# A change to a kernel

A Trainium2 kernel in Tile for eight cores. Each change is traced through the code before it is run; then its result is given, and at the end why.

## The inputs

From the reference program:

~~~python
kernel_name = 'mk_prb_d1_jaxref_r8_5c60a5'
~~~

The reference program's inputs, by name, type and shape, before any split over the cores:

~~~text
L0_attn_x: bfloat16 [16, 256, 128]
L0_attn_Wq: bfloat16 [128, 128]
L0_attn_bq: bfloat16 [128]
L0_attn_Wk: bfloat16 [128, 128]
L0_attn_bk: bfloat16 [128]
L0_attn_Wv: bfloat16 [128, 128]
L0_attn_bv: bfloat16 [128]
L0_attn_Wo: bfloat16 [128, 128]
L0_attn_bo: bfloat16 [128]
L0_attn_R: bfloat16 [8, 8]
L0_ffn_router_w: bfloat16 [8, 128]
L0_ffn_w1: bfloat16 [8, 512, 128]
L0_ffn_b1: bfloat16 [8, 512]
L0_ffn_w2: bfloat16 [8, 128, 512]
L0_ffn_b2: bfloat16 [8, 128]
~~~

## The kernel

This version passes the check below.

~~~python
import math
from concourse import bass, mybir
BF = mybir.dt.bfloat16
F32 = mybir.dt.float32
U32 = mybir.dt.uint32
AF = mybir.ActivationFunctionType
ALU = mybir.AluOpType
AX = mybir.AxisListType
ET = mybir.EngineType
E, NT, C = 8, 4, 128
MESH = ("core_a", "core_b", "hbm")
AG = "R p f -> S p R f"
def input_shard_spec():
    return {
        "L0_attn_x": (MESH, None, None),
        "L0_ffn_w1": (MESH, None, None),
        "L0_ffn_b1": (MESH, None),
        "L0_ffn_w2": (MESH, None, None),
    }
def kernel(tc, ins, outs):
    nc = tc.nc
    with tc.sbuf_pool(name="const", bufs=1) as cp, tc.sbuf_pool(name="work", bufs=1) as wp, \
            tc.sbuf_pool(name="hp", bufs=14) as hp, tc.sbuf_pool(name="tmpp", bufs=3) as tmpp, tc.tile_pool(name="dp", bufs=1, space=bass.MemoryType.DRAM) as dp, \
            tc.psum_pool(name="at", bufs=2) as atp, tc.psum_pool(name="hq", bufs=4) as hqp, \
            tc.psum_pool(name="yp", bufs=2) as yp:
        with tc.manual_schedule(engines={ET.PE, ET.Activation, ET.DVE, ET.Pool, ET.SP}):
            body(tc, nc, ins, outs, cp, wp, hp, tmpp, dp, atp, hqp, yp)
def body(tc, nc, ins, outs, cp, wp, hp, tmpp, dp, atp, hqp, yp):
    x = ins["L0_attn_x"]
    W = [ins["L0_attn_W" + s] for s in "qkvo"]
    bq, bk, bv, bo = (ins["L0_attn_b" + s] for s in "qkvo")
    R = ins["L0_attn_R"]
    rw = ins["L0_ffn_router_w"]
    w1, b1, w2, b2 = (ins["L0_ffn_" + s] for s in ("w1", "b1", "w2", "b2"))
    out = outs[0]
    D = C - 1
    nc.scalar.preload_act_table_set("natural_log_exp_and_others")
    x_sb = cp.tile([128, NT, C], BF, name="x_sb")
    w1n = cp.tile([128, 4, C], BF, name="w1n")
    w2n = cp.tile([128, 512], BF, name="w2n")
    wn = cp.tile([128, 4, C], BF, name="wn")
    b1n = cp.tile([128, 4], BF, name="b1n")
    rw_sb = cp.tile([E, C], BF, name="rw_sb")
    w1f = cp.tile([128, 4, C], BF, name="w1f")
    wf = cp.tile([128, 3, C], BF, name="wf")
    bG = cp.tile([128, C], BF, name="bG")
    rr = cp.tile([128, 8], BF, name="rr")
    nc.sync.dma_start(out=x_sb[:, 0:2, :], in_=x[0, :, :].rearrange("(p j) c -> p j c", j=2))
    nc.scalar.dma_start(out=w1n[:], in_=w1[0, :, :].rearrange("(p j) c -> p j c", j=4))
    nc.sync.dma_start(out=x_sb[:, 2:4, :], in_=x[1, :, :].rearrange("(j p) c -> p j c", j=2))
    nc.scalar.dma_start(out=wn[:, 0, :], in_=W[0][:, :])
    nc.sync.dma_start(out=wn[:, 2, :], in_=W[2][:, :])
    nc.scalar.dma_start(out=wn[:, 1, :], in_=W[1][:, :])
    nc.sync.dma_start(out=w2n[:], in_=w2[0, :, :])
    nc.scalar.dma_start(out=rr[:], in_=R[:, :].rearrange("(o d) m -> o d m", o=1).broadcast_to([16, 8, 8]))
    nc.sync.dma_start(out=rw_sb[:], in_=rw[:, :])
    nc.sync.dma_start(out=wn[:, 3, :], in_=W[3][:, :])
    ones = cp.tile([128, 128], BF, name="ones")
    nc.vector.memset(ones[:], 1.0)
    ident = cp.tile([128, 128], BF, name="ident")
    nc.gpsimd.affine_select(out=ident[:], in_=ones[:], compare_op=ALU.is_equal, fill=0.0, base=0, pattern=[[-1, 128]], channel_multiplier=1)
    nc.gpsimd.dma_start(out=b1n[:], in_=b1[0, :].rearrange("(p j) -> p j", j=4))
    bqkv = cp.tile([128, 3], BF, name="bqkv")
    for k, bb in enumerate((bq, bk, bv)):
        nc.gpsimd.dma_start(out=bqkv[:, k:k + 1], in_=bb[:].rearrange("(p o) -> p o", o=1))
    warm = cp.tile([128, 512], BF, name="warm")
    nc.vector.memset(warm[:], 1.0)
    eps = cp.tile([128, 1], F32, name="eps")
    nc.vector.memset(eps[:], 1e-5)
    eps8 = cp.tile([128, 1], F32, name="eps8")
    nc.vector.memset(eps8[:], 1e-8)
    xn = wp.tile([128, NT, C], BF, name="xn")
    nc.vector.memset(xn[:, :, D:C], 1.0)
    gateb = wp.tile([128, NT, C], BF, name="gateb")
    nc.vector.memset(gateb[:], 0.0)
    nc.vector.memset(gateb[:, :, 32:33], 1.0)
    nc.vector.memset(bG[:], 0.0)
    nc.sync.dma_start(out=bG[0:8, :], in_=b2[:, :])
    nc.sync.dma_start(out=bG[32:33, :], in_=bo[:].rearrange("(o c) -> o c", o=1))
    w1o = wp.tile([128, 512], BF, name="w1o")
    w2o = wp.tile([128, 512], BF, name="w2o")
    w1a = wp.tile([128, E, 512], BF, name="w1a")
    w2a = wp.tile([128, E, 512], BF, name="w2a")
    every0 = wp.tile([128, 8, 256], BF, name="every0")
    every2 = dp.tile([8, 128, 128], BF, name="every2")
    every3 = dp.tile([8, 128, 128], BF, name="every3")
    with tc.collective(replica_groups=[list(range(8))], shared_outs=[w1a[:], w2a[:], every0[:], every2[:], every3[:]], sems=5) as cc:
        bd = cp.tile([128, 16, 8], BF, name="bd")
        nc.gpsimd.affine_select(out=bd[:], in_=ones[:].rearrange("p (h m) -> p h m", m=8), compare_op=ALU.is_ge, fill=0.0, base=0, pattern=[[-8, 16], [0, 8]], channel_multiplier=1)
        nc.gpsimd.affine_select(out=bd[:], in_=bd[:], compare_op=ALU.is_ge, fill=0.0, base=7, pattern=[[8, 16], [0, 8]], channel_multiplier=-1)
        bdf = bd[:].rearrange("p h m -> p (h m)")
        bdneg = cp.tile([128, 128], BF, name="bdneg")
        nc.vector.tensor_scalar(bdneg[:], bdf, -0.5, None, ALU.mult)
        def warmup(n, cols=512):
            ps = atp.tile([128, 512], F32, name="wps", tag="at")
            for _ in range(n):
                nc.tensor.matmul(ps[:, 0:cols], lhsT=ones[:], rhs=warm[:, 0:cols], start=True, stop=True)
        warmup(4)
        def tr(ps, srcs, at=0):
            for i, s in enumerate(srcs):
                nc.tensor.transpose(ps[:, at + i * 128:at + (i + 1) * 128], s, ident[:])
        def tps(pool, tag):
            return pool.tile([128, 1024], BF, name="tps", tag=tag)
        xT = wp.tile([128, 512], BF, name="xT")
        xnT = wp.tile([128, 512], BF, name="xnT")
        psx = tps(hqp, "h")
        tr(psx, [x_sb[:, t, :] for t in range(NT)])
        st = wp.tile([128, NT, 6], F32, name="st")
        mv = wp.tile([128, NT, 2], F32, name="mv")
        rstd = wp.tile([128, NT, 1], F32, name="rstd")
        lnv = wp.tile([128, NT, 1], F32, name="lnv")
        warmup(3, 128)
        for t in range(2):
            nc.vector.bn_stats(st[:, t, :], x_sb[:, t, :])
        nc.vector.tensor_tensor(w1f[:, 0:2, 0:D], w1n[:, 0:2, D:C].broadcast_to([128, 2, D]), w1n[:, 0:2, 0:D], ALU.subtract)
        nc.vector.tensor_scalar(w1f[:, :, D:C], b1n[:].rearrange("p (j o) -> p j o", o=1), -1.0, None, ALU.mult)
        for j in (2, 3):
            nc.scalar.activation(w1f[:, j, 0:D], w1n[:, j, 0:D], AF.Identity, bias=w1n[:, j, D:C], scale=-1.0)
        ps1 = [tps(hqp, "h"), tps(hqp, "h")]
        for k in range(2):
            tr(ps1[k], [w1f[:, 2 * k + j, :] for j in range(2)])
            nc.scalar.copy(w1o[:, k * 256:(k + 1) * 256], ps1[k][:, 0:256])
        warmup(6, 128)
        for t in range(2, 4):
            nc.vector.bn_stats(st[:, t, :], x_sb[:, t, :])
        for t in range(NT):
            nc.vector.bn_aggr(mv[:, t, :], st[:, t, :])
        nc.scalar.activation(lnv[:], mv[:, :, 1:2], AF.Ln, bias=eps[:])
        nc.scalar.activation(rstd[:], lnv[:], AF.Exp, scale=-0.5)
        nc.scalar.copy(xT[:], psx[:, 0:512])
        def gather(k, dst, src, pat=AG):
            inc = cc.remote_dma_broadcast_einops(dst, src, remote_sem=cc.sems[k], repeat=pat)
            cc.wait_inc(cc.sems[k], inc, acquire=[dst])
        gather(0, w1a[:], w1o[:])
        nc.vector.tensor_tensor(wf[:, :, 0:D], wn[:, 0:3, 0:D], wn[:, 0:3, D:C].broadcast_to([128, 3, D]), ALU.subtract)
        nc.vector.tensor_copy(wf[:, :, D:C], bqkv[:].rearrange("p (k o) -> p k o", o=1))
        for t in range(NT):
            (nc.vector if t < 3 else nc.gpsimd).tensor_scalar(xn[:, t, 0:D], x_sb[:, t, 0:D], mv[:, t, 0:1], rstd[:, t, :], ALU.subtract, ALU.mult)
        bdr = cp.tile([128, 16, 8], BF, name="bdr")
        nc.gpsimd.tensor_mul(bdr[:], bd[:], rr[:].rearrange("p (o m) -> p o m", o=1).broadcast_to([128, 16, 8]))
        bdrf = bdr[:].rearrange("p h m -> p (h m)")
        wT = cp.tile([128, 520], BF, name="wT")
        ps5 = tps(atp, "at")
        nc.tensor.transpose(ps5[:, 512:520], rw_sb[:], ident[0:8, 0:8])
        tr(ps5, [wf[:, 1, :], wf[:, 0, :], wf[:, 2, :], wn[:, 3, :]])
        nc.scalar.copy(wT[:], ps5[:, 0:520])
        wkT, wqT, wvT, woT, rwT = (wT[:, a:b] for a, b in ((0, 128), (128, 256), (256, 384), (384, 512), (512, 520)))
        w2v = w2n[:].rearrange("c (p j) -> c j p", j=4)
        ps2 = tps(hqp, "h")
        tr(ps2, [w2v[:, j, :] for j in range(4)])
        nc.scalar.copy(w2o[:], ps2[:, 0:512])
        gather(1, w2a[:], w2o[:])
        isq = 1.0 / math.sqrt(8.0)
        wR = cp.tile([128, 2, 128], BF, name="wR")
        wrp = hqp.tile([128, 512], F32, name="wrp", tag="h")
        ps4 = tps(atp, "at")
        warmup(8, 128)
        for t in range(2):
            tr(ps4, [xn[:, t, :]], t * 128)
        nc.vector.tensor_copy(xnT[:, 0:256], ps4[:, 0:256])
        for k in range(2):
            nc.tensor.matmul(wrp[:, k * 128:(k + 1) * 128], lhsT=wf[:, k, :], rhs=bdrf, start=True, stop=True)
        ps4 = tps(hqp, "h")
        for t in range(2, 4):
            tr(ps4, [xn[:, t, :]], t * 128)
        nc.vector.tensor_copy(xnT[:, 256:512], ps4[:, 256:512])
        nc.vector.tensor_scalar(wR[:].rearrange("p a b -> p (a b)"), wrp[:, 0:256], isq, None, ALU.mult)
        lgs = wp.tile([128, NT + 1, E], F32, name="lgs")
        lg = hqp.tile([128, 512], F32, name="lg", tag="h")
        for t in range(NT):
            nc.tensor.matmul(lg[:, t * 8:t * 8 + 8], lhsT=xT[:, t * 128:(t + 1) * 128], rhs=rwT, start=True, stop=True)
        nc.tensor.matmul(lg[:, 32:40], lhsT=ones[:], rhs=rwT, start=True, stop=True)
        nc.vector.tensor_copy(lgs[:].rearrange("p t e -> p (t e)"), lg[:, 0:40])
        def square(nm, wt):
            ps = atp.tile([128, 512], F32, name="ps" + nm, tag="at")
            nc.tensor.matmul(ps[:], lhsT=wt, rhs=xnT[:], start=True, stop=True)
            t2 = wp.tile([128, 512], BF, name="t2" + nm)
            nc.scalar.activation(t2[:], ps[:], AF.Square, scale=isq)
            return t2
        t2k = square("k", wkT)
        t2q = square("q", wqT)
        vv = wp.tile([128, NT, C], BF, name="vv")
        vps = hqp.tile([128, 512], F32, name="vps", tag="h")
        for t in range(NT):
            sl = slice(t * 128, (t + 1) * 128)
            nc.tensor.matmul(vps[:, sl], lhsT=xnT[:, sl], rhs=wvT, start=True, stop=True)
        nc.vector.tensor_copy(vv[:].rearrange("p t c -> p (t c)"), vps[:])
        bc = [128, NT, E]
        lo = wp.tile([128, NT, E], F32, name="lo")
        nc.gpsimd.tensor_tensor(lo[:], lgs[:, NT:NT + 1, :].broadcast_to(bc), mv[:, :, 0:1].broadcast_to(bc), ALU.mult)
        nc.gpsimd.tensor_tensor(lo[:], lgs[:, 0:NT, :], lo[:], ALU.subtract)
        nc.gpsimd.tensor_tensor(lo[:], lo[:], rstd[:].broadcast_to(bc), ALU.mult)
        iota8 = cp.tile([128, NT, 2, E], U32, name="iota8")
        nc.gpsimd.iota(iota8[:].rearrange("p t k e -> p (t k) e"), pattern=[[0, 2 * NT], [1, E]], base=0, channel_multiplier=0)
        ak = atp.tile([128, 512], F32, name="ak", tag="at")
        for t in range(NT):
            sl = slice(t * 128, (t + 1) * 128)
            nc.tensor.matmul(ak[:, sl], lhsT=xnT[:, sl], rhs=wR[:, 1, :], start=True, stop=False)
            nc.tensor.matmul(ak[:, sl], lhsT=t2k[:, sl], rhs=bdneg[:], start=False, stop=True)
        kp = wp.tile([128, 512], BF, name="kp")
        nc.scalar.activation(kp[:], ak[:], AF.Exp)
        aq = atp.tile([128, 512], F32, name="aq", tag="at")
        nc.tensor.matmul(aq[:], lhsT=wR[:, 0, :], rhs=xnT[:], start=True, stop=False)
        nc.tensor.matmul(aq[:], lhsT=bdneg[:], rhs=t2q[:], start=False, stop=True)
        qp = wp.tile([128, 512], BF, name="qp")
        nc.scalar.activation(qp[:], aq[:], AF.Exp)
        top = wp.tile([128, NT, 8], F32, name="top")
        tix = wp.tile([128, NT, 8], U32, name="tix")
        for t in range(NT):
            nc.vector.max(top[:, t, :], lo[:, t, :])
        for t in range(NT):
            nc.vector.max_index(tix[:, t, :], top[:, t, :], lo[:, t, :])
        pe_ = wp.tile([128, NT, E], F32, name="pe_")
        nc.gpsimd.tensor_tensor(pe_[:], lo[:], top[:, :, 0:1].broadcast_to(bc), ALU.subtract)
        nc.scalar.activation(pe_[:], pe_[:], AF.Exp)
        msk2 = wp.tile([128, NT, 2, E], F32, name="msk2")
        nc.vector.tensor_tensor(msk2[:], iota8[:], tix[:, :, 0:2].rearrange("p t (k o) -> p t k o", o=1).broadcast_to([128, NT, 2, E]), ALU.is_equal)
        msk = wp.tile([128, NT, E], F32, name="msk")
        nc.gpsimd.tensor_tensor(msk[:], msk2[:, :, 0, :], msk2[:, :, 1, :], ALU.add)
        hs, ys = {}, {}
        gate = wp.tile([128, NT, E], F32, name="gate")
        acc = wp.tile([128, NT, C], F32, name="acc")
        mine = wp.tile([128, NT, C], BF, name="mine")
        def hunit(e, t, eng):
            ps = hqp.tile([128, 512], F32, name="hps", tag="h")
            for j in range(4):
                js = slice(j * 128, (j + 1) * 128)
                nc.tensor.matmul(ps[:, js], lhsT=w1a[:, e, js], rhs=xnT[:, t * 128:(t + 1) * 128], start=True, stop=True)
            h = hp.tile([128, 512], BF, name="h", tag="hs")
            if eng == "s":
                nc.scalar.activation(h[:], ps[:], AF.Relu, scale=-1.0)
            else:
                nc.vector.tensor_scalar(h[:], ps[:], -1.0, 0.0, ALU.mult, ALU.max)
            hs[e, t] = h
        units = [(e, t) for e in range(E) for t in (0, 1)] + [(e, 2) for e in range(E)] + [(e, 3) for e in range(E)]
        state = {"h": 0, "y": 0}
        def h_next(eng=None):
            i = state["h"]
            state["h"] += 1
            e, t = units[i]
            hunit(e, t, eng or ("v" if i % 8 in ((2, 5, 7) if i < 16 else (2, 5)) else "s"))
        def y_next():
            i = state["y"]
            state["y"] += 1
            e, t = units[i]
            single = i >= 16
            g, k = divmod(i, 4)
            if single:
                g, k = i, 0
            if k == 0:
                ys[g] = (atp if single and i % 2 else yp).tile([128, 4, C], F32, name="y", tag="at" if single and i % 2 else "y")
            y, h = ys[g], hs[e, t]
            for j in range(4):
                js = slice(j * 128, (j + 1) * 128)
                nc.tensor.matmul(y[:, k, :], lhsT=h[:, js], rhs=w2a[:, e, js], start=(j == 0), stop=(j == 3))
            if single:
                dst = mine if e == E - 1 else acc
                nc.vector.scalar_tensor_tensor(dst[:, t, :], y[:, k, :], gate[:, t, e:e + 1], acc[:, t, :], ALU.mult, ALU.add)
            elif k == 3:
                tmp = tmpp.tile([128, 4, C], BF, name="tmp", tag="tmp")
                if True:
                    gb = gate[:, 0:2, e - 1:e + 1].rearrange("p t e -> p e t").rearrange("p e (t o) -> p e t o", o=1).broadcast_to([128, 2, 2, C])
                    nc.vector.tensor_tensor(tmp[:].rearrange("p (e t) c -> p e t c", e=2), y[:].rearrange("p (e t) c -> p e t c", e=2), gb, ALU.mult)
                    nc.gpsimd.tensor_tensor(acc[:, 0:2, :], acc[:, 0:2, :], tmp[:, 0:2, :], ALU.add)
                    dst = mine if e == E - 1 else acc
                    nc.gpsimd.tensor_tensor(dst[:, 0:2, :], acc[:, 0:2, :], tmp[:, 2:4, :], ALU.add)
            tail = out[:, :, :].rearrange("(r b) (h p) c -> b h r (p c)", b=2, h=2)
            if i == 15:
                gather(2, every0[:], mine[:, 0:2, :].rearrange("p t c -> p (t c)"))
                nc.sync.dma_start(out=out[:, :, :].rearrange("(r b) (p j) c -> b p r (j c)", b=2, j=2)[0], in_=every0[:])
            elif i == 23:
                gather(3, every2[:], mine[:, 2, :], "R p f -> S R p f")
                nc.sync.dma_start(out=tail[1, 0], in_=every2[:].rearrange("r p c -> r (p c)"))
            elif i == 31:
                gather(4, every3[:], mine[:, 3, :], "R p f -> S R p f")
                nc.sync.dma_start(out=tail[1, 1], in_=every3[:].rearrange("r p c -> r (p c)"))
        kvps = hqp.tile([128, 512], F32, name="kvps", tag="h")
        for b in range(2):
            for j in range(2):
                t = b * 2 + j
                nc.tensor.matmul(kvps[:, b * 128:(b + 1) * 128], lhsT=kp[:, t * 128:(t + 1) * 128], rhs=vv[:, t, :], start=(j == 0), stop=(j == 1))
        kvb = wp.tile([128, 2, 128], BF, name="kvb")
        nc.vector.tensor_mul(kvb[:], kvps[:, 0:256].rearrange("p (b f) -> p b f", b=2), bdf.rearrange("p (o f) -> p o f", o=1).broadcast_to([128, 2, 128]))
        h_next("v")
        zps = atp.tile([128, 512], F32, name="zps", tag="at")
        nc.tensor.matmul(zps[:], lhsT=bdf, rhs=qp[:], start=True, stop=True)
        z = wp.tile([128, 512], F32, name="z")
        nc.scalar.activation(z[:], zps[:], AF.Ln, bias=eps8[:])
        nc.scalar.activation(z[:], z[:], AF.Exp, scale=-1.0)
        ssum = wp.tile([128, NT], F32, name="ssum")
        den = wp.tile([128, NT, 1], F32, name="den")
        denf = den[:].rearrange("p t o -> p (t o)")
        pm = wp.tile([128, NT, E], F32, name="pm")
        nc.gpsimd.tensor_tensor(pm[:], pe_[:], msk[:], ALU.mult)
        h_next("v")
        ops = atp.tile([128, 512], F32, name="ops", tag="at")
        for b in range(2):
            nc.tensor.matmul(ops[:, b * 256:(b + 1) * 256], lhsT=kvb[:, b, :], rhs=qp[:, b * 256:(b + 1) * 256], start=True, stop=True)
        nc.vector.reduce_sum(ssum[:], pe_[:], AX.X)
        nc.vector.reduce_sum(denf, pm[:], AX.X)
        nc.vector.scalar_tensor_tensor(denf, ssum[:], 1e-9, denf, ALU.mult, ALU.add)
        nc.vector.reciprocal(den[:], den[:])
        nc.gpsimd.tensor_tensor(gate[:], pm[:], den[:].broadcast_to(bc), ALU.mult)
        nc.gpsimd.tensor_copy(gateb[:, :, 0:8], gate[:])
        h_next("s")
        h_next("s")
        oT = wp.tile([128, 512], BF, name="oT")
        nc.vector.tensor_mul(oT[:], ops[:], z[:])
        h_next("s")
        G = wp.tile([128, 512], BF, name="G")
        ps6 = tps(atp, "at")
        tr(ps6, [gateb[:, t, :] for t in range(NT)])
        nc.scalar.copy(G[:], ps6[:, 0:512])
        h_next("s")
        y_next()
        h_next("s")
        y_next()
        base = atp.tile([128, 512], F32, name="base", tag="at")
        for t in range(NT):
            sl = slice(t * 128, (t + 1) * 128)
            nc.tensor.matmul(base[:, sl], lhsT=G[:, sl], rhs=bG[:], start=True, stop=False)
            nc.tensor.matmul(base[:, sl], lhsT=oT[:, sl], rhs=woT, start=False, stop=True)
        nc.vector.tensor_tensor(acc[:], base[:].rearrange("p (t c) -> p t c", t=NT), x_sb[:], ALU.add)
        while state["y"] < 32:
            if state["h"] < 32:
                h_next()
            if state["h"] - state["y"] > 4 or state["h"] == 32:
                y_next()
                if state["h"] - state["y"] > 5:
                    y_next()
~~~

## The check

Each version is built for the chip and then run in the instruction-level simulator with its race detector on. The run must end, and the outputs must be finite and agree with the reference within bounds. A version can fail by a data race, a semaphore race, a deadlock, NaN or inf, wrong values, a read of memory that it has not written, or a refusal by the build. The simulator fills memory that was never written with NaN and refuses most reads of bytes that still belong to an earlier tile. Tile gives a tile its slot at its first write; tiles of one tag take their slots in the order in which the code first writes them, while other ready work may be reordered; a deadlock over slots is found when the kernel is built.

## Change 1, to the kernel above

~~~diff
--- before.py
+++ after.py
@@ -1,5 +1,5 @@
 import math
-from concourse import bass, mybir
+from concourse import mybir
 BF = mybir.dt.bfloat16
 F32 = mybir.dt.float32
 U32 = mybir.dt.uint32
@@ -20,12 +20,12 @@
 def kernel(tc, ins, outs):
     nc = tc.nc
     with tc.sbuf_pool(name="const", bufs=1) as cp, tc.sbuf_pool(name="work", bufs=1) as wp, \
-            tc.sbuf_pool(name="hp", bufs=14) as hp, tc.sbuf_pool(name="tmpp", bufs=3) as tmpp, tc.tile_pool(name="dp", bufs=1, space=bass.MemoryType.DRAM) as dp, \
+            tc.sbuf_pool(name="hp", bufs=14) as hp, \
             tc.psum_pool(name="at", bufs=2) as atp, tc.psum_pool(name="hq", bufs=4) as hqp, \
             tc.psum_pool(name="yp", bufs=2) as yp:
         with tc.manual_schedule(engines={ET.PE, ET.Activation, ET.DVE, ET.Pool, ET.SP}):
-            body(tc, nc, ins, outs, cp, wp, hp, tmpp, dp, atp, hqp, yp)
-def body(tc, nc, ins, outs, cp, wp, hp, tmpp, dp, atp, hqp, yp):
+            body(tc, nc, ins, outs, cp, wp, hp, atp, hqp, yp)
+def body(tc, nc, ins, outs, cp, wp, hp, atp, hqp, yp):
     x = ins["L0_attn_x"]
     W = [ins["L0_attn_W" + s] for s in "qkvo"]
     bq, bk, bv, bo = (ins["L0_attn_b" + s] for s in "qkvo")
@@ -59,10 +59,6 @@
     nc.vector.memset(ones[:], 1.0)
     ident = cp.tile([128, 128], BF, name="ident")
     nc.gpsimd.affine_select(out=ident[:], in_=ones[:], compare_op=ALU.is_equal, fill=0.0, base=0, pattern=[[-1, 128]], channel_multiplier=1)
-    nc.gpsimd.dma_start(out=b1n[:], in_=b1[0, :].rearrange("(p j) -> p j", j=4))
-    bqkv = cp.tile([128, 3], BF, name="bqkv")
-    for k, bb in enumerate((bq, bk, bv)):
-        nc.gpsimd.dma_start(out=bqkv[:, k:k + 1], in_=bb[:].rearrange("(p o) -> p o", o=1))
     warm = cp.tile([128, 512], BF, name="warm")
     nc.vector.memset(warm[:], 1.0)
     eps = cp.tile([128, 1], F32, name="eps")
@@ -82,15 +78,17 @@
     w1a = wp.tile([128, E, 512], BF, name="w1a")
     w2a = wp.tile([128, E, 512], BF, name="w2a")
     every0 = wp.tile([128, 8, 256], BF, name="every0")
-    every2 = dp.tile([8, 128, 128], BF, name="every2")
-    every3 = dp.tile([8, 128, 128], BF, name="every3")
+    every2 = wp.tile([64, 8, 256], BF, name="every2")
+    every3 = wp.tile([64, 8, 256], BF, name="every3")
     with tc.collective(replica_groups=[list(range(8))], shared_outs=[w1a[:], w2a[:], every0[:], every2[:], every3[:]], sems=5) as cc:
+        nc.gpsimd.dma_start(out=b1n[:], in_=b1[0, :].rearrange("(p j) -> p j", j=4))
+        bqkv = cp.tile([128, 3], BF, name="bqkv")
+        for k, bb in enumerate((bq, bk, bv)):
+            nc.gpsimd.dma_start(out=bqkv[:, k:k + 1], in_=bb[:].rearrange("(p o) -> p o", o=1))
         bd = cp.tile([128, 16, 8], BF, name="bd")
         nc.gpsimd.affine_select(out=bd[:], in_=ones[:].rearrange("p (h m) -> p h m", m=8), compare_op=ALU.is_ge, fill=0.0, base=0, pattern=[[-8, 16], [0, 8]], channel_multiplier=1)
         nc.gpsimd.affine_select(out=bd[:], in_=bd[:], compare_op=ALU.is_ge, fill=0.0, base=7, pattern=[[8, 16], [0, 8]], channel_multiplier=-1)
         bdf = bd[:].rearrange("p h m -> p (h m)")
-        bdneg = cp.tile([128, 128], BF, name="bdneg")
-        nc.vector.tensor_scalar(bdneg[:], bdf, -0.5, None, ALU.mult)
         def warmup(n, cols=512):
             ps = atp.tile([128, 512], F32, name="wps", tag="at")
             for _ in range(n):
@@ -129,7 +127,7 @@
         nc.scalar.activation(rstd[:], lnv[:], AF.Exp, scale=-0.5)
         nc.scalar.copy(xT[:], psx[:, 0:512])
         def gather(k, dst, src, pat=AG):
-            inc = cc.remote_dma_broadcast_einops(dst, src, remote_sem=cc.sems[k], repeat=pat)
+            inc = cc.remote_dma_broadcast_einops(dst, src, remote_sem=cc.sems[k], repeat=pat, **({} if pat is AG else {"sizes": {"j": 2}}))
             cc.wait_inc(cc.sems[k], inc, acquire=[dst])
         gather(0, w1a[:], w1o[:])
         nc.vector.tensor_tensor(wf[:, :, 0:D], wn[:, 0:3, 0:D], wn[:, 0:3, D:C].broadcast_to([128, 3, D]), ALU.subtract)
@@ -164,6 +162,8 @@
         for t in range(2, 4):
             tr(ps4, [xn[:, t, :]], t * 128)
         nc.vector.tensor_copy(xnT[:, 256:512], ps4[:, 256:512])
+        bdneg = cp.tile([128, 128], BF, name="bdneg")
+        nc.vector.tensor_scalar(bdneg[:], bdf, -0.5, None, ALU.mult)
         nc.vector.tensor_scalar(wR[:].rearrange("p a b -> p (a b)"), wrp[:, 0:256], isq, None, ALU.mult)
         lgs = wp.tile([128, NT + 1, E], F32, name="lgs")
         lg = hqp.tile([128, 512], F32, name="lg", tag="h")
@@ -217,7 +217,7 @@
         nc.vector.tensor_tensor(msk2[:], iota8[:], tix[:, :, 0:2].rearrange("p t (k o) -> p t k o", o=1).broadcast_to([128, NT, 2, E]), ALU.is_equal)
         msk = wp.tile([128, NT, E], F32, name="msk")
         nc.gpsimd.tensor_tensor(msk[:], msk2[:, :, 0, :], msk2[:, :, 1, :], ALU.add)
-        hs, ys = {}, {}
+        hs = {}
         gate = wp.tile([128, NT, E], F32, name="gate")
         acc = wp.tile([128, NT, C], F32, name="acc")
         mine = wp.tile([128, NT, C], BF, name="mine")
@@ -238,42 +238,28 @@
             i = state["h"]
             state["h"] += 1
             e, t = units[i]
-            hunit(e, t, eng or ("v" if i % 8 in ((2, 5, 7) if i < 16 else (2, 5)) else "s"))
+            hunit(e, t, eng or ("v" if i % 4 == 2 else "s"))
         def y_next():
             i = state["y"]
             state["y"] += 1
             e, t = units[i]
-            single = i >= 16
-            g, k = divmod(i, 4)
-            if single:
-                g, k = i, 0
-            if k == 0:
-                ys[g] = (atp if single and i % 2 else yp).tile([128, 4, C], F32, name="y", tag="at" if single and i % 2 else "y")
-            y, h = ys[g], hs[e, t]
+            y = (atp if i % 2 else yp).tile([128, C], F32, name="y", tag="at" if i % 2 else "y")
+            h = hs[e, t]
             for j in range(4):
                 js = slice(j * 128, (j + 1) * 128)
-                nc.tensor.matmul(y[:, k, :], lhsT=h[:, js], rhs=w2a[:, e, js], start=(j == 0), stop=(j == 3))
-            if single:
-                dst = mine if e == E - 1 else acc
-                nc.vector.scalar_tensor_tensor(dst[:, t, :], y[:, k, :], gate[:, t, e:e + 1], acc[:, t, :], ALU.mult, ALU.add)
-            elif k == 3:
-                tmp = tmpp.tile([128, 4, C], BF, name="tmp", tag="tmp")
-                if True:
-                    gb = gate[:, 0:2, e - 1:e + 1].rearrange("p t e -> p e t").rearrange("p e (t o) -> p e t o", o=1).broadcast_to([128, 2, 2, C])
-                    nc.vector.tensor_tensor(tmp[:].rearrange("p (e t) c -> p e t c", e=2), y[:].rearrange("p (e t) c -> p e t c", e=2), gb, ALU.mult)
-                    nc.gpsimd.tensor_tensor(acc[:, 0:2, :], acc[:, 0:2, :], tmp[:, 0:2, :], ALU.add)
-                    dst = mine if e == E - 1 else acc
-                    nc.gpsimd.tensor_tensor(dst[:, 0:2, :], acc[:, 0:2, :], tmp[:, 2:4, :], ALU.add)
-            tail = out[:, :, :].rearrange("(r b) (h p) c -> b h r (p c)", b=2, h=2)
+                nc.tensor.matmul(y[:], lhsT=h[:, js], rhs=w2a[:, e, js], start=(j == 0), stop=(j == 3))
+            dst = mine if e == E - 1 else acc
+            nc.vector.scalar_tensor_tensor(dst[:, t, :], y[:], gate[:, t, e:e + 1], acc[:, t, :], ALU.mult, ALU.add)
+            tail = out[:, :, :].rearrange("(r b) (h p j) c -> b h p r (j c)", b=2, h=2, j=2)
             if i == 15:
                 gather(2, every0[:], mine[:, 0:2, :].rearrange("p t c -> p (t c)"))
                 nc.sync.dma_start(out=out[:, :, :].rearrange("(r b) (p j) c -> b p r (j c)", b=2, j=2)[0], in_=every0[:])
             elif i == 23:
-                gather(3, every2[:], mine[:, 2, :], "R p f -> S R p f")
-                nc.sync.dma_start(out=tail[1, 0], in_=every2[:].rearrange("r p c -> r (p c)"))
+                gather(3, every2[:], mine[:, 2, :], "R (p j) f -> S p R (j f)")
+                nc.sync.dma_start(out=tail[1, 0], in_=every2[:])
             elif i == 31:
-                gather(4, every3[:], mine[:, 3, :], "R p f -> S R p f")
-                nc.sync.dma_start(out=tail[1, 1], in_=every3[:].rearrange("r p c -> r (p c)"))
+                gather(4, every3[:], mine[:, 3, :], "R (p j) f -> S p R (j f)")
+                nc.sync.dma_start(out=tail[1, 1], in_=every3[:])
         kvps = hqp.tile([128, 512], F32, name="kvps", tag="h")
         for b in range(2):
             for j in range(2):
@@ -312,9 +298,7 @@
         tr(ps6, [gateb[:, t, :] for t in range(NT)])
         nc.scalar.copy(G[:], ps6[:, 0:512])
         h_next("s")
-        y_next()
-        h_next("s")
-        y_next()
+        h_next("s")
         base = atp.tile([128, 512], F32, name="base", tag="at")
         for t in range(NT):
             sl = slice(t * 128, (t + 1) * 128)
~~~

### Trace

1. The hunks in order.
 - The import loses `bass`; pools `tmpp` and `dp` go, and the `body` signature shrinks to match.
 - The DMAs into `b1n` and `bqkv` move to the first lines inside `tc.collective`.
 - `every2` and `every3` change from DRAM `[8,128,128]` to SBUF `[64,8,256]` BF.
 - `bdneg` moves to after the second `xnT` copy.
 - `gather` passes `sizes={"j": 2}` for any pattern other than `AG`.
 - `ys` goes; the vector share of `h_next` becomes `i % 4 == 2`.
 - `y_next` becomes one unit per `y` tile: tag `y` for even i, tag `at` for odd i. `tmp` and the Pool adds go.
 - `tail` and the patterns of gathers 3 and 4 change.
 - Two `y_next()` before `base` are dropped.

2. Names. `bass` was used only in `bass.MemoryType.DRAM`, in the removed pool. `tmpp`, `dp` and `ys` have no remaining use. The call and the definition both list `cp, wp, hp, atp, hqp, yp`, so the names close.

3. Moved loads. `b1n` is first read at `w1f[:, :, D:C]`, and `bqkv` at `wf[:, :, D:C]`. Both reads come later in the code than the new DMA lines, so the writer is known to Tile before the reader. The DMAs stay on the Pool queue, behind `ident`'s `affine_select` and ahead of `bd`. `bd` does not read them. No wait precedes them inside the block in the printed lines. Closed.

4. `bdneg`. It reads `bdf`, written by two Pool instructions well earlier. Its readers are the matmuls `rhs=bdneg[:]` into `ak` and `lhsT=bdneg[:]` into `aq`, both after `square`. DVE now issues it between the `xnT` copy and `wR`. The PE instructions before it need only `bdrf`, which comes from `bd` and `rr`, so no PE instruction earlier in order waits on `bdneg`. Closed.

5. Loop counts. Explicit `h_next` calls: v, v, s, s, s, then s after `G`, then s: 7 units, as before with the two y units removed. So h=7, y=0 on entering the loop.
 - Trip 1: h=8; 8-0>4 gives y=1; 7>5 gives y=2.
 - Trip 2: h=9; y=3; 6>5 gives y=4.
 - Trip 3: h=10; y=5; 5>5 is false.
 - From there each trip adds one h and one y: at h=20, y=15.
 - At h=32, y=27; then one y per trip until 32.
 At most 8 h tiles are unread, against `bufs=14`. The dictionary `hs[e, t]` is always filled first, as y stays behind h.

6. Values. Is `acc` initialised before the first accumulation? Every `y_next()` now runs after `nc.vector.tensor_tensor(acc[:], base..., x_sb[:])`. Unit 0 is (0,0), adding to `acc[:,0,:]` with `gate[:,0,0:1]`. Unit 14 is (7,0) and 15 is (7,1); both write `mine`, with `acc` holding e=0..6. Unit 23 is (7,2), unit 31 is (7,3). Each gather follows the last write of the slice it sends. The sum is fp32 where the grouped form rounded `tmp` to BF. `in0` is PSUM and `in1` SBUF, so only one tensor comes from PSUM, as the Trainium skill's PSUM page demands; the pointer scalar does not count. The gate scalar and `acc` start in one quadrant.

7. PSUM. Pools are 2+4+2 = 8 banks; a `[128,C]` F32 tile is 512 bytes, padded to a bank. Does the new use of `at` make a cycle? First writes in tag `at` run ops, ps6, base, y1, y3, ... `base` needs the slot of ops, freed by `oT` on DVE. y1 takes ps6's, freed by the `G` copy on ScalarE. y3 takes base's, freed by the `acc` add on DVE. y5 takes y1's, freed by its `scalar_tensor_tensor`.
 Tag `y`: y0, y2, then y4 waits on y0's read. DVE order in trip 1: unit 7 is evacuated by ScalarE (7%4=3), then y0 and y1. PE order: h7, y0, y1. Each DVE item depends only on earlier PE items and `gate`.
 In the middle, unit 10 (10%4=2) goes to DVE in trip 4, after the reads of y0 to y4; PE issues those first too. Tag `h` has 4 slots and its release follows the same order. `start=(j == 0)` clears bits in a bank holding only this group, so nothing else is lost. No cycle appears.

8. `every2` in SBUF: space. Each is 8*256*2 = 4096 bytes a partition, 8192 for both, less 3*1024 for `tmp`. The large tiles (`w1a`, `w2a` 8192 each, `hp` 14336, `every0` 4096) leave the rest far under 208 KiB. Closed.

9. Gather patterns. The source `mine[:, 2, :]` is `[128,128]`, so `(p j)` with j=2 gives p=64. The destination for one R is `[64, (2*128)]`, and with R, `[64,8,256]`, which equals `every2`. Gathers 0 to 2 pass `AG`, the same object by default, so `pat is AG` is true for them and no sizes are sent. For 3 and 4 the literal differs, so sizes go in.

10. Does the transfer address properly? The Trainium skill's DMA page warns that an SBUF pattern whose non-leading dim steps whole partitions mis-addresses. If the source were handed over as `p j f`, the `j` step would be one partition. Yet p and j are adjacent in the source in partition order, so `(p j)` folds to a single dim of 128 partitions. The destination is p partitions, then j and f within the row: legal for dim 0. Flat element order matches on both sides. Whether the helper folds the source is not printed; the lines force no illegal form, and the finding is an open risk rather than a failure.

11. Output layout. t=2 and t=3 were loaded by `(j p) c -> p j c` from `x[1]`, so t=2 holds rows 0..127. `tail` is `(h p j) c -> b h p r (j c)`: h=0 row 2p+j, columns c. `every2[p, r, j*128+c]` holds `mine` row 2p+j of rank r. `tail[1,0]` is `[64,8,256]`, same as `every2[:]`; `tail[1,1]` pairs with t=3. Every destination element is named once. The old `every0` path for b=0 is unchanged.

12. Semaphores. Five sems, one per gather; each `inc` comes from its own call and is waited on with `acquire=[dst]`. The SP DMA reads `every2` after that. `every2` has no other local writer, and all five outputs are in `shared_outs`. The peers write disjoint R slices. No wait can be met by another gather's increments.

13. Weighing. Accumulation order, slots, layout and semaphores close. The riskiest new access is the 128-to-64 partition regroup into `every2[:]`; the adjacency of `(p j)` and the matching read `tail[1, 0], in_=every2[:]` close its index arithmetic, leaving only the unseen form in which the source is lowered. The forecast is a pass, with a refusal or misplaced values in that gather as the leading alternative.

Verdict before the run: it passes the check (chance of passing: 77 in 100).

### Result

The version passed the check.

## Why change 1 passed

A near version read memory that it had not written, or went out of bounds:

~~~text
concourse.bass_interp.WorkerFailure: Worker process crashed during simulation: 1 (exit code 1), 2 (exit code 1), 3 (exit code 1), 4 (exit code 1), 5 (exit code 1), 6 (exit code 1), 7 (exit code 1)
Worker 1 raised RuntimeError: Attempt to read data for sbuf tensor acc_334 (id: 56) accessed memory that's uninitialized
(The other workers' errors are in this exception's `raised`, and on stderr.)
~~~

From that version to this one:

~~~diff
--- before.py
+++ after.py
@@ -299,7 +299,5 @@
         nc.scalar.copy(G[:], ps6[:, 0:512])
         h_next("s")
-        y_next()
-        h_next("s")
-        y_next()
+        h_next("s")
         base = atp.tile([128, 512], F32, name="base", tag="at")
         for t in range(NT):
~~~

The rule comes from the code: `acc` has no value until `nc.vector.tensor_tensor(acc[:], base[:].rearrange("p (t c) -> p t c", t=NT), x_sb[:], ALU.add)` writes all four t slices, and every unit of the new `y_next` reads `acc[:, t, :]`, because its `scalar_tensor_tensor` adds to the old sum at once.

The passing version calls `y_next()` only in the loop after that line. The two calls before `base` are gone, and the seventh `h_next` call, an `h_next("s")`, stays. Unit 0 therefore finds `acc[:, 0, :]` written.

The near version differs only by those calls. Its units 0 and 1, (0,0) and (0,1), read `acc` before any instruction had written it, which matches the message: "sbuf tensor acc_334 (id: 56) accessed memory that's uninitialized". Likely the first such read was unit 0's; the message names no instruction. Dependencies follow the order of the code, so nothing held these reads back for the later write. By the code, that write would also have replaced the two results (not run).

The kernel before the change had the same two early calls. There units 0 to 15 were grouped by four, and `acc` was touched only at `k == 3`. Units 0 and 1 have k = 0 and 1, so they only ran matmuls into a `y` tile.

On a chip. No chip run of this version is shown, and a pass in the simulator leaves that open.

The trace in hindsight. The forecast was right. Step 6 decided it: it asked whether `acc` is written before the first accumulation and closed that with the order of `y_next()` after the `base` add. Two steps have false words. Step 4: "need only `bdrf`"; the matmuls before `ak` also read `wf`, `xT`, `rwT`, `ones`, `wkT`, `wqT`, `wvT` and `xnT`; none reads `bdneg`, so its close stands. Step 7: "depends only on earlier PE items and `gate`"; each `scalar_tensor_tensor` also reads `acc`, written earlier on DVE. Step 10 left the helper's lowering of `(p j)` open, and step 13 ranked it riskiest; the pass settles that for the simulator only.

To carry over. When grouped accumulation becomes an update per unit, check every call placed before the line that initialises the accumulator: a call that only filled PSUM before may now read the accumulator at once.
